# A change to a kernel

A Trainium2 kernel in raw Bass. Each change is traced through the code before it is run; then its result is given, and at the end why.

## The inputs

From the reference program:

~~~python
kernel_name = 'mk_decoder_preln_d1_seqx_r4_ac3cd5'
~~~

The reference program's inputs, by name, type and shape:

~~~text
x: float32 [4, 512, 512]
fside_BxS2xS2_0: float32 [4, 512, 512]
ctx_1024: float32 [4, 512, 256]
L0_attn_in_proj_w: float32 [2368, 512]
L0_attn_conv_w: float32 [1280, 4]
L0_attn_conv_b: float32 [1280]
L0_attn_dt_bias: float32 [64]
L0_attn_A_log: float32 [64]
L0_attn_D: float32 [64]
L0_attn_norm_w: float32 [1024]
L0_attn_out_proj_w: float32 [512, 1024]
L0_ffn_router_w: float32 [8, 512]
L0_ffn_gate_w: float32 [8, 1024, 512]
L0_ffn_up_w: float32 [8, 1024, 512]
L0_ffn_down_w: float32 [8, 512, 1024]
~~~

## The kernel

This version passes the check below. Parts that the changes do not touch are left out, as marked.

~~~python
from contextlib import ExitStack
import concourse.bass as bass
from concourse import mybir
F32 = mybir.dt.float32
BF16 = mybir.dt.bfloat16
ALU = mybir.AluOpType
ACT = mybir.ActivationFunctionType
AX = mybir.AxisListType
P = 128
B, L, D = 4, 512, 512
TT = L // P
KD = D // P
DIN, HEADS, HD, N, CHUNK, KC = 1024, 64, 16, 128, 64, 4
CONV = DIN + 2 * N
PROJ = DIN + CONV + HEADS
NCC = CONV // P
NX = DIN // P
# ... lines 18 to 22 left out
E, I = 8, 1024
# ... lines 24 to 26 left out
NT = B * TT
PAIR = 2
PIECES = 12
# ... lines 30 to 35 left out
CONSTS = 22
class Count:
    def __init__(self, ctx, nc, name, per):
        self.sem, self.per = ctx.enter_context(nc.semaphore(name)), per
    def at(self, i, k):
        return i * self.per + (self.per + k)
    def before(self, i, k):
        return i * self.per + k
class Own:
    def __init__(self, count, eng, i):
        self.c, self.eng, self.i, self.n = count, eng, i, 0
    def link(self, ins):
        self.n += 1
        ins.then_inc(self.c.sem, 1)
        self.eng.wait_ge(self.c.sem, self.c.at(self.i, self.n))
    def close(self):
        assert self.n <= self.c.per, self.n
        if self.n < self.c.per:
            self.eng.sem_inc(self.c.sem, self.c.per - self.n)
def decoder_layer(nc, x, guw, guwT, dnw, dnwT, winT, conv_w, conv_b, dt_bias, a_log, d_skip,
                  norm_w, woutT, rwT, gateT, upT, downT, out):
    x2_dram = nc.dram_tensor("x2_dram", [B, P, TT, D], F32, kind="Internal").ap()
    zh_dram = nc.dram_tensor("zh_dram", [B, TT, P, KD, P], BF16, kind="Internal").ap()
    zl_dram = nc.dram_tensor("zl_dram", [B, TT, P, KD, P], BF16, kind="Internal").ap()
    wt_dram = nc.dram_tensor("wt_dram", [B, P, E * TT], F32, kind="Internal").ap()
# ... lines 61 to 63 left out
def first_pass(nc, x, guw, guwT, dnw, dnwT, winT, conv_w, conv_b, dt_bias, a_log, d_skip,
               norm_w, woutT, rwT, x2_dram, zh_dram, zl_dram, wt_dram):
    with ExitStack() as ctx:
        def sb(name, shape, dt=F32):
            return ctx.enter_context(nc.sbuf_tensor(name, shape, dt))
        def sem(name):
            return ctx.enter_context(nc.semaphore(name))
        counts = []
        def count(name, per):
            counts.append(Count(ctx, nc, name, per))
            return counts[-1]
        ps = ctx.enter_context(nc.psum_tensor("ps", [P, 8, 512], F32))
        win_h = sb("win_h", [P, KD, PROJ], BF16)
        win_l = sb("win_l", [P, KD, PROJ], BF16)
        wout_h = sb("wout_h", [P, NX, D], BF16)
        wout_l = sb("wout_l", [P, NX, D], BF16)
# ... lines 80 to 83 left out
        alog_bc = sb("alog_bc", [P, HEADS])
        expa_bc = sb("expa_bc", [P, HEADS])
        dcol = sb("dcol", [P, NX])
        nw = sb("nw", [P, NX])
# ... lines 88 to 106 left out
        xin = sb("xin", [P, TT, D])
# ... lines 108 to 118 left out
        big = sb("big", [P, 3 * TT * DIN])
# ... lines 120 to 129 left out
        S = sb("S", [P, DIN])
        edec = sb("edec", [P, 2, TT, HEADS])
        cdec = sb("cdec", [P, 2, TT, HEADS])
        gm = sb("gm", [P, TT, CHUNK])
        scr = sb("scr", [P, 6656])
        bh = scr[:, 0:512].bitcast(BF16).rearrange("p (b t h) -> p b t h", b=2, t=CHUNK)
        bl = scr[:, 512:1024].bitcast(BF16).rearrange("p (b t h) -> p b t h", b=2, t=CHUNK)
        mu = scr[:, 2048:4096].bitcast(BF16).rearrange("p (s b c t h) -> p s b c t h", s=2, b=2, c=2, t=CHUNK)
        xdd = scr[:, 4096:5120]
        y = scr[:, 5120:6144]
        junk = scr[:, 6144:6656].bitcast(BF16)
        hth = scr[:, 0:1024].bitcast(BF16).rearrange("p (b k t) -> p b k t", b=2, k=NX)
        htl = scr[:, 1024:2048].bitcast(BF16).rearrange("p (b k t) -> p b k t", b=2, k=NX)
        qxT = scr[:, 0:1024].bitcast(BF16).rearrange("p (k t) -> p k t", k=KD)
        qwT = scr[:, 1024:2048].bitcast(BF16).rearrange("p (k t) -> p k t", k=KD)
        wnat = scr[:, 2048:4096].rearrange("p (t d) -> p t d", t=TT)
        w2nat = scr[:, 2048:3072].rearrange("p (t d) -> p t d", t=TT)
        w2Tr = scr[:, 3072:4096].rearrange("p (t d) -> p t d", t=2)
        wTr = scr[:, 4096:6144].rearrange("p (t d) -> p t d", t=TT)
        qx = scr[:, 4096:5120].bitcast(BF16).rearrange("p (t d) -> p t d", t=TT)
        qw = scr[:, 5120:6144].bitcast(BF16).rearrange("p (t d) -> p t d", t=TT)
        wscb = scr[:, 6144:6656]
# ... lines 152 to 161 left out
        hq = sb("hq", [P, 2, D])
        sg = sb("sg", [P, 2, IQ])
        av = zn[:, :, 0:IQ]
        eu = [v.rearrange("p (t h) -> p t h", t=CHUNK) for v in (scr[:, 1024:1536], scr[:, 1536:2048], hq[:, 0, :])]
# ... lines 166 to 170 left out
        lg = sb("lg", [P, TT, E])
        pe_ = sb("pe_", [P, TT, E])
        pr = sb("pr", [P, TT, E])
        gt = scr[:, 4096:4352].rearrange("p (t a b) -> p t a b", t=TT, a=E)
        eq = scr[:, 4352:4608].rearrange("p (t a b) -> p t a b", t=TT, a=E)
        sums = sb("sums", [P, TT])
# ... lines 177 to 186 stand in the diff
        s_wl = sem("s_wl")
        s_expa = sem("s_expa")
        s_pass = sem("s_pass")
        ldx = count("ldx", 16)
        ldc = count("ldc", 16)
# ... lines 192 to 212 left out
        xt = count("xt", NX + 1)
        xta = count("xta", NX + 1)
        xtd = count("xtd", NX)
# ... lines 216 to 220 left out
        ecd = count("ecd", 2)
# ... lines 222 to 226 left out
        bhi = count("bhi", U)
# ... lines 228 to 232 left out
        mr = count("mr", U)
        xhr = count("xhr", TT)
        xlr = count("xlr", TT)
        yd = count("yd", U)
        xddr = count("xddr", TT)
# ... lines 238 to 243 stand in the diff
        hgr = count("hgr", TT)
        sqr = count("sqr", TT)
        ht = count("ht", 2 * TT)
        hh = count("hh", 2 * TT)
# ... lines 248 to 268 left out
        t3f = count("t3f", TT)
        t3h = count("t3h", TT)
        t3l = count("t3l", TT)
        lgp = count("lgp", TT)
# ... lines 273 to 281 stand in the diff
                    if what == "x":
                        take_x(i + 1, j)
                    else:
                        put_out(i, j)
            scan(B - 1)
            for j in range(QSTEPS):
                put_out(B - 1, j)
# ... lines 289 to 304 stand in the diff
                sp.wait_ge(znr.sem, znr.before(i, 2 * TT))
                sp.sem_inc(s_pass, 1)
                sp.dma_start(xc[:], x[i]).then_inc(ldc.sem, 16)
                if more:
                    sp.wait_ge(t1.sem, t1.at(i, TT))
                    sp.sem_inc(s_pass, 1)
                    sp.dma_start(xin[:], x[i + 1]).then_inc(ldx.sem, 16)
# ... lines 312 to 322 left out
                sp.dma_start(x2_dram[i], xc[:]).then_inc(stx.sem, 16)
                for tt in range(TT):
                    sp.wait_ge(t3l.sem, t3l.at(i, tt + 1))
                    sp.sem_inc(s_pass, 1)
                    sp.dma_start(zh_dram[i, tt], z3h[:, tt % 2]).then_inc(stz[tt % 2].sem, 16)
                    sp.dma_start(zl_dram[i, tt], z3l[:, tt % 2]).then_inc(stz[tt % 2].sem, 16)
                sp.wait_ge(wtr.sem, wtr.at(i, 1))
                sp.sem_inc(s_pass, 1)
                sp.dma_start(wt_dram[i], wt[:].rearrange("p e t -> p (e t)")).then_inc(stw.sem, 16)
            with sp.Fori(0, B - 1) as i:
                row(i, True)
            row(B - 1, False)
            for c in (stx, stz[0], stz[1], stw):
                sp.wait_ge(c.sem, c.per * (B + 1))
        @block.gpsimd
        def _(pool):
            for c in counts:
                pool.sem_inc(c.sem, c.per)
            done = [0]
            def step(ins):
                done[0] += 1
                ins.then_inc(s_const, 1)
                pool.wait_ge(s_const, done[0])
            def select(view, op, fill, pattern, mult):
                step(nc.gpsimd.affine_select(out=view, in_=view, compare_op=op, fill=fill, base=0,
                                             pattern=pattern, channel_multiplier=mult))
# ... lines 349 to 353 left out
            select(tie[:], ALU.is_gt, 0.0, [[1, E], [-1, E]], 0)
            step(nc.gpsimd.memset(in_a[0:CHUNK, :], 1.0))
            step(nc.gpsimd.memset(in_b[CHUNK:P, :], 1.0))
            for h in (0, CHUNK):
                r = slice(h, h + CHUNK)
# ... lines 359 to 362 left out
            assert done[0] == CONSTS
            pool.wait_ge(s_small, 7 * 16)
            def scan(i):
                pool.wait_ge(x2r.sem, x2r.before(i, TT))
                pool.wait_ge(wtr.sem, wtr.before(i, 1))
                def low(u):
# ... lines 369 to 371 left out
                    nc.gpsimd.tensor_tensor(
                        bl[:, u % 2], dal[:, tt, q * UH:(q + 1) * UH].unsqueeze(1).to_broadcast([P, CHUNK, UH]),
                        upto[:], ALU.mult).then_inc(blo.sem, 1)
                def to_end(tt):
                    if tt:
                        pool.wait_ge(sn.sem, sn.at(i, 4 * tt))
                    nc.gpsimd.tensor_tensor(
                        xdd[:].rearrange("p (h d) -> p h d", h=HEADS),
                        xdt[:, tt, :].rearrange("p (h d) -> p h d", h=HEADS),
                        edec[:, 1, tt, :].unsqueeze(2).to_broadcast([P, HEADS, HD]),
                        ALU.mult).then_inc(xddr.sem, 1)
                def gated(tt):
# ... lines 384 to 397 stand in the diff
                to_end(0)
                for u in range(U):
# ... lines 400 to 406 stand in the diff
                    if q == 6 and tt + 1 < TT:
                        to_end(tt + 1)
                gated(TT - 1)
            with pool.Fori(0, B) as i:
# ... lines 411 to 424 stand in the diff
                    act.wait_ge(pj.sem, pj.at(i, n + 1))
                    if n >= 2:
                        act.wait_ge(cv.sem, cv.at(i, n - 1))
                        act.wait_ge(act_x.sem, act_x.at(i, n - 1))
                    nc.scalar.activation(xraw[:, n % 2, KC - 1:], ps[:, 2 + n % 2, :], ACT.Copy)
                    nc.scalar.activation(cacc[:, n % 2, :], ps[:, 2 + n % 2, :], ACT.Identity,
                                         bias=cb[:, cc:cc + 1],
                                         scale=cw[:, cc, KC - 1:KC]).then_inc(raw.sem, 1)
# ... lines 433 to 436 left out
                def back(j):
                    act.wait_ge(xt.sem, xt.at(i, j + 1))
                    if j == 0:
                        nc.scalar.activation(btok[:], ps[:, 0, :].rearrange("p (t c) -> p t c", t=TT),
                                             ACT.Copy).then_inc(xta.sem, 1)
                    else:
                        nc.scalar.activation(xall[:, j - 1, :], xall[:, j - 1, :], ACT.Identity,
                                             scale=dcol[:, j - 1:j]).then_inc(xta.sem, 1)
                if j == 0:
# ... lines 446 to 449 left out
                    for tt in range(TT):
                        act.wait_ge(t1.sem, t1.at(i, tt + 1))
                        nc.scalar.activation(xnh[:, :, tt * P:(tt + 1) * P],
                                             ps[:, tt % 2, :].rearrange("p (k t) -> p k t", k=KD),
                                             ACT.Copy).then_inc(t1h.sem, 1)
                elif j <= NCC:
                    n = j - 1
                    conv_in(n)
                    if n == 1:
                        act.wait_ge(v_in.sem, v_in.at(i, 1))
                        own = Own(own_a, act, i)
                        own.link(nc.scalar.activation(dte[:], dta[:], ACT.Exp, scale=-1.0))
# ... lines 462 to 464 left out
                        nc.scalar.activation(edec[:].rearrange("p c t h -> p (c t h)"), ps[:, 4, :],
                                             ACT.Exp).then_inc(ecd.sem, 1)
                    if n == 2:
                        act.wait_ge(cum.sem, cum.at(i, 2))
                        nc.scalar.activation(cdec[:].rearrange("p c t h -> p (c t h)"), ps[:, 4, :],
                                             ACT.Exp).then_inc(ecd.sem, 1)
# ... lines 471 to 481 left out
            def scan(i):
# ... lines 483 to 488 left out
                def gate_out(g):
                    act.wait_ge(gate_p.sem, gate_p.at(i, g + 1))
                    nc.scalar.activation(gs[:, g // 2, (g % 2) * 512:(g % 2 + 1) * 512], ps[:, 5, :],
                                         ACT.Copy).then_inc(gate_e.sem, 1)
# ... lines 493 to 495 left out
                def decays(u):
# ... lines 497 to 499 left out
                    nc.scalar.activation(eu[u % 3].rearrange("p t h -> p (t h)"), ps[:, u % 2, :],
                                         ACT.Exp).then_inc(ex.sem, 1)
# ... lines 502 to 509 left out
                def x_high(tt):
                    if tt >= 2:
                        act.wait_ge(yd.sem, yd.at(i, (tt - 1) * UPT))
                    nc.scalar.activation(xsp[:, tt % 2, 0, :], xdt[:, tt, :], ACT.Copy).then_inc(xhr.sem, 1)
                act.wait_ge(x2r.sem, x2r.before(i, TT))
                act.wait_ge(t3.sem, t3.before(i, TT))
                act.wait_ge(xtd.sem, xtd.at(i, NX))
# ... lines 517 to 538 left out
            def put_out(i, j):
# ... lines 540 to 544 left out
                if j < TT:
# ... lines 546 to 548 left out
                    for g in (2 * j, 2 * j + 1):
# ... lines 550 to 552 left out
                        nc.scalar.activation(hth[:, g // 2 % 2, (g % 2) * 4:(g % 2) * 4 + 4, :],
                                             ps[:, 5 + g % 2, :].rearrange("p (k t) -> p k t", k=4),
                                             ACT.Copy).then_inc(hh.sem, 1)
# ... lines 556 to 562 left out
                elif j in (7, 12):
# ... lines 564 to 566 left out
                    nc.scalar.activation(wscb, ps[:, 7, :], ACT.Copy).then_inc(wsb.sem, 1)
                elif j in (8, 13):
                    for g in range(2 * TT):
# ... lines 570 to 574 left out
                        nc.scalar.activation(dst, src, ACT.Copy).then_inc(qc.sem, 1)
# ... lines 576 to 582 left out
                elif j == 16:
                    for tt in range(TT):
# ... lines 585 to 587 left out
                        nc.scalar.activation(zTf[:], ps[:, 5 + tt % 2, :].rearrange("p (k t) -> p k t", k=KD),
                                             ACT.Copy).then_inc(t3f.sem, 1)
                        if tt < 2:
                            act.wait_ge(stz[tt].sem, stz[tt].before(i, 64))
                        else:
                            act.wait_ge(stz[tt % 2].sem, stz[tt % 2].at(i, 32))
                        nc.scalar.activation(z3h[:, tt % 2], ps[:, 5 + tt % 2, :].rearrange("p (k t) -> p k t", k=KD),
                                             ACT.Copy).then_inc(t3h.sem, 1)
# ... lines 596 to 618 stand in the diff
                link(nc.vector.reciprocal(r0[:], d[:]))
                link(nc.vector.tensor_tensor(r1[:], r0[:], r0[:], ALU.mult))
                link(nc.vector.tensor_tensor(r1[:], r1[:], v[:], ALU.mult))
                link(nc.vector.tensor_scalar(r1[:], r1[:], -0.5, 1.5, ALU.mult, ALU.add))
                link(nc.vector.tensor_tensor(r[:], r1[:], r0[:], ALU.mult))
            def norm(link, src, dst, m, v, d, r, var, std, k, ready):
# ... lines 625 to 633 left out
                for tt in range(TT):
                    nc.vector.tensor_scalar(dst[:, tt, :], src[:, tt, :], m[:, tt, 0:1], r[:, tt:tt + 1],
                                            ALU.subtract, ALU.mult).then_inc(ready.sem, 1)
            owns = {}
            def take_x(i, j):
# ... lines 639 to 641 left out
                def conv(n):
                    cc = (n + NX) if n < 2 else n - 2
                    dve.wait_ge(raw.sem, raw.at(i, n + 1))
                    for j in range(KC - 1):
                        ins = nc.vector.scalar_tensor_tensor(
                            out=cacc[:, n % 2, :], in0=xraw[:, n % 2, j:j + L], scalar=cw[:, cc, j:j + 1],
                            in1=cacc[:, n % 2, :], op0=ALU.mult, op1=ALU.add)
# ... lines 649 to 651 left out
                def back(j):
                    dve.wait_ge(xt.sem, xt.at(i, j + 1))
                    h = P // HD
                    for tt in range(TT):
                        ins = nc.vector.tensor_tensor(
                            xdt[:, tt, (j - 1) * P:j * P].rearrange("p (h d) -> p h d", h=h),
                            ps[:, j % 2, tt * P:(tt + 1) * P].rearrange("p (h d) -> p h d", h=h),
                            dt[:, tt, (j - 1) * h:j * h].unsqueeze(2).to_broadcast([P, h, HD]), ALU.mult)
                    ins.then_inc(xtd.sem, 1)
                if j == 0:
                    dve.wait_ge(hgr.sem, hgr.before(i, TT))
                    dve.wait_ge(su.sem, su.before(i, 4 * TT))
                    dve.wait_ge(ldx.sem, ldx.at(i, 16))
                    norm(link, xin, xin, mvx, vex, sdx, rsx, var_x, std_x, std_x.at(i, 1), zxr)
                    for tt in range(TT):
                        dve.wait_ge(t1h.sem, t1h.at(i, tt + 1))
                        nc.vector.tensor_tensor(xnl[:, :, tt * P:(tt + 1) * P],
                                                ps[:, tt % 2, :].rearrange("p (k t) -> p k t", k=KD),
                                                xnh[:, :, tt * P:(tt + 1) * P], ALU.subtract).then_inc(t1l.sem, 1)
                elif j <= NCC:
                    n = j - 1
                    if n == 1:
# ... lines 674 to 676 left out
                        nc.vector.scalar_tensor_tensor(out=dta[:], in0=dtv[:], scalar=-1.0, in1=dtv[:],
                                                       op0=ALU.mult, op1=ALU.max).then_inc(v_in.sem, 1)
# ... lines 679 to 681 left out
                        link(nc.vector.scalar_tensor_tensor(
                            out=da[:], in0=dt[:], scalar=-1.0,
                            in1=expa_bc[:].unsqueeze(1).to_broadcast([P, TT, HEADS]),
                            op0=ALU.mult, op1=ALU.mult))
                        link(nc.vector.tensor_copy(dah[:], da[:]))
                        nc.vector.tensor_tensor(dal[:], da[:], dah[:], ALU.subtract).then_inc(dar.sem, 1)
                    conv(n)
                    if n == 3:
                        dve.wait_ge(gp.sem, gp.at(i, 1))
                        nc.vector.tensor_tensor(gm[:], ps[:, 4, 0:TT * CHUNK].rearrange("p (t c) -> p t c", t=TT),
                                                gmask[:].unsqueeze(1).to_broadcast([P, TT, CHUNK]),
                                                ALU.mult).then_inc(gmr.sem, 1)
                    if n >= 5:
                        back(n - 4)
                elif j == NCC + 1:
                    back(NX - 2)
                    back(NX - 1)
                elif j == NCC + 2:
                    back(NX)
                    owns["x"].close()
            def scan(i):
                owns["v"] = Own(own_v, dve, i)
                link = owns["v"].link
                def high(u):
# ... lines 706 to 708 left out
                    nc.vector.tensor_tensor(
                        bh[:, u % 2], dah[:, tt, q * UH:(q + 1) * UH].unsqueeze(1).to_broadcast([P, CHUNK, UH]),
                        upto[:], ALU.mult).then_inc(bhi.sem, 1)
                def product(u):
                    dve.wait_ge(ex.sem, ex.at(i, u + 1))
                    nc.vector.tensor_tensor(eu[u % 3], eu[u % 3],
                                            gm[:, u // UPT, :].unsqueeze(2).to_broadcast([P, CHUNK, UH]),
                                            ALU.mult).then_inc(prd.sem, 1)
                def low(u):
                    dve.wait_ge(mhr.sem, mhr.at(i, u + 1))
                    for c in range(2):
                        r = slice(c * CHUNK, (c + 1) * CHUNK)
                        ins = nc.vector.tensor_tensor(mu[r, 1, u % 2, c], eu[u % 3][r], mu[r, 0, u % 2, c],
                                                      ALU.subtract)
                    ins.then_inc(mr.sem, 1)
                def heads(ap):
# ... lines 725 to 734 stand in the diff
                def from_state(tt):
                    if tt:
                        dve.wait_ge(hgr.sem, hgr.at(i, tt))
                    nc.vector.tensor_tensor(
                        heads(y), heads(ps[:, 6:8, :].rearrange("p a b -> p (a b)")),
                        edec[:, 0, tt, :].unsqueeze(2).to_broadcast([P, HEADS, HD]), ALU.mult).then_inc(ysc.sem, 1)
                def combine(tt, a):
                    dve.wait_ge(ysc.sem, ysc.at(i, tt + 1))
                    dve.wait_ge(yd.sem, yd.at(i, tt * UPT + (a + 1) * UPT // 2))
                    half = y[:, a * 512:(a + 1) * 512]
                    nc.vector.tensor_tensor(half, half, ps[:, 2 + a, :], ALU.add).then_inc(yc.sem, 1)
                dve.wait_ge(x2r.sem, x2r.before(i, TT))
                nc.vector.memset(S[:], 0.0).then_inc(s0.sem, 1)
# ... lines 748 to 771 left out
            def put_out(i, j):
# ... lines 773 to 775 left out
                w = IQ if lin else D
                src, wn, wr = (av, w2nat, w2Tr) if lin else (zn[:], wnat, wTr)
                def add_x1(tt):
                    dve.wait_ge(op.sem, op.at(i, tt + 1))
                    nc.vector.scalar_tensor_tensor(out=xc[:, tt, :], in0=ps[:, 7, :],
                                                   scalar=rs[:, tt:tt + 1], in1=xc[:, tt, :],
                                                   op0=ALU.mult, op1=ALU.add).then_inc(x1r.sem, 1)
                if j < TT:
                    for g in (2 * j, 2 * j + 1):
                        dve.wait_ge(hh.sem, hh.at(i, g + 1))
                        half = slice((g % 2) * 4, (g % 2) * 4 + 4)
                        nc.vector.tensor_tensor(htl[:, g // 2 % 2, half, :],
                                                ps[:, 5 + g % 2, :].rearrange("p (k t) -> p k t", k=4),
                                                hth[:, g // 2 % 2, half, :], ALU.subtract).then_inc(hl.sem, 1)
# ... lines 790 to 800 left out
                elif j in (5, 10):
# ... lines 802 to 813 left out
                    nc.vector.scalar_tensor_tensor(out=ra[:, 0:n], in0=axm[:, 0:n], scalar=QEPS, in1=ra[:, 0:n],
                                                   op0=ALU.max, op1=ALU.mult).then_inc(rat.sem, 1)
# ... lines 816 to 821 left out
                elif j in (6, 11):
# ... lines 823 to 830 left out
                    nc.vector.tensor_scalar(wsc[:], wsc[:], QEPS, 1.0 / QMAX, ALU.max,
                                            ALU.mult).then_inc(wsr.sem, 1)
                elif j in (7, 12):
# ... lines 834 to 846 left out
                    for v, r, q, t in both:
                        nc.vector.tensor_scalar(q[:, t, 0:w], v[:, t, :], MAGIC, None,
                                                ALU.subtract).then_inc(qr.sem, 1)
                elif j in (9, 14):
                    dve.wait_ge(wsb.sem, wsb.at(i, lin + 1))
                    for tt in range(TT):
# ... lines 853 to 855 left out
                        if lin == 0:
# ... lines 857 to 860 left out
                            nc.vector.scalar_tensor_tensor(out=h, in0=bank, scalar=xsc[:, tt:tt + 1],
                                                           in1=wscb, op0=ALU.mult, op1=ALU.mult).then_inc(hr.sem, 1)
                            dve.wait_ge(sgr.sem, sgr.at(i, tt + 1))
                            nc.vector.tensor_tensor(av[:, tt, :], sg[:, tt % 2, :], hq[:, tt % 2, IQ:],
                                                    ALU.mult).then_inc(ar.sem, 1)
                        else:
                            link(nc.vector.scalar_tensor_tensor(out=h, in0=bank,
                                                                scalar=xsc[:, tt:tt + 1], in1=wscb,
                                                                op0=ALU.mult, op1=ALU.mult))
# ... lines 870 to 873 left out
                elif j == 16:
                    for tt in range(TT):
                        dve.wait_ge(t3h.sem, t3h.at(i, tt + 1))
                        nc.vector.tensor_tensor(z3l[:, tt % 2], ps[:, 5 + tt % 2, :].rearrange("p (k t) -> p k t", k=KD),
                                                z3h[:, tt % 2], ALU.subtract).then_inc(t3l.sem, 1)
                elif j == 17:
                    dve.wait_ge(lgp.sem, lgp.at(i, TT))
                    link(nc.vector.tensor_copy(lg[:], ps[:, 7, 0:TT * E].rearrange("p (t e) -> p t e", t=TT)))
                    link(nc.vector.tensor_reduce(mx[:], lg[:], AX.X, ALU.max))
                    ex8 = [P, TT, E]
                    nc.vector.tensor_tensor(lg[:], lg[:], mx[:].unsqueeze(2).to_broadcast(ex8),
                                            ALU.subtract).then_inc(lgi.sem, 1)
# ... lines 886 to 888 left out
                    link(nc.vector.tensor_tensor(pr[:], pe_[:], sums[:].unsqueeze(2).to_broadcast(ex8), ALU.mult))
                    for tt in range(TT):
                        pj_, pi_ = (pr[:, tt].unsqueeze(1).to_broadcast([P, E, E]),
                                    pr[:, tt].unsqueeze(2).to_broadcast([P, E, E]))
# ... lines 893 to 895 left out
                    link(nc.vector.tensor_tensor(eq, eq, tie[:].unsqueeze(1).to_broadcast([P, TT, E, E]), ALU.mult))
                    link(nc.vector.tensor_tensor(gt, gt, eq, ALU.add))
                    link(nc.vector.tensor_tensor(gt, gt, pr[:].unsqueeze(2).to_broadcast([P, TT, E, E]), ALU.mult))
                    link(nc.vector.tensor_reduce(mass[:], gt, AX.X, ALU.add))
                    dve.wait_ge(stw.sem, stw.before(i, 16))
                    link(nc.vector.tensor_scalar(keep[:], mass[:], TOP_P, None, ALU.is_le))
# ... lines 902 to 913 stand in the diff
                return nc.tensor.matmul(dst, wl, mh, start=False, stop=last)
            def take_x(i, j):
                def proj(n):
                    c0 = DIN + ((n + NX) if n < 2 else n - 2) * P
# ... lines 918 to 921 left out
                    for k in range(KD):
                        ins = mm3(ps[:, 2 + n % 2, :], win_h[:, k, c0:c0 + P], win_l[:, k, c0:c0 + P],
# ... lines 924 to 939 left out
                if j == 0:
                    pe.wait_ge(su.sem, su.before(i, 4 * TT))
                    pe.wait_ge(hgr.sem, hgr.before(i, TT))
                    for tt in range(TT):
# ... lines 944 to 946 left out
                        for k in range(KD):
                            ins = nc.tensor.transpose(ps[:, tt % 2, k * P:(k + 1) * P],
                                                      xin[:, tt, k * P:(k + 1) * P], ident[:])
                        ins.then_inc(t1.sem, 1)
                elif j <= NCC:
# ... lines 952 to 967 left out
                    if n == 2:
                        pe.wait_ge(ecd.sem, ecd.at(i, 1))
# ... lines 970 to 973 left out
                    if n == 3:
                        pe.wait_ge(act_x.sem, act_x.at(i, 2))
                        pe.wait_ge(ecd.sem, ecd.at(i, 2))
# ... lines 977 to 988 left out
            def scan(i):
# ... lines 990 to 1025 left out
                def from_state(tt, c):
# ... lines 1027 to 1037 left out
                    ins.then_inc(yo.sem, 1)
# ... lines 1039 to 1046 left out
                pe.wait_ge(xtd.sem, xtd.at(i, NX))
                pe.wait_ge(xta.sem, xta.at(i, NX + 1))
# ... lines 1049 to 1064 left out
            def put_out(i, j):
# ... lines 1066 to 1147 left out
                elif j == 16:
                    for tt in range(TT):
                        pe.wait_ge(znr.sem, znr.at(i, TT + tt + 1))
                        if tt >= 2:
                            pe.wait_ge(t3l.sem, t3l.at(i, tt - 1))
                        for k in range(KD):
                            ins = nc.tensor.transpose(ps[:, 5 + tt % 2, k * P:(k + 1) * P],
                                                      zn[:, tt, k * P:(k + 1) * P], ident[:])
                        ins.then_inc(t3.sem, 1)
# ... lines 1157 to 1163 stand in the diff
        def sb(name, shape, dt=F32):
            return ctx.enter_context(nc.sbuf_tensor(name, shape, dt))
        def sem(name):
            return ctx.enter_context(nc.semaphore(name))
        counts = []
        def count(name, per):
            counts.append(Count(ctx, nc, name, per))
            return counts[-1]
        pp = ctx.enter_context(nc.psum_tensor("pp", [P, 8, 512], F32))
        acc = sb("acc", [P, NT, D])
        zh = sb("zh", [P, B, TT, KD, P], BF16)
        zl = sb("zl", [P, B, TT, KD, P], BF16)
        wts = sb("wts", [P, B, E, TT])
        wcur = sb("wcur", [P, 2, B, TT])
        guh = sb("guh", [P, PAIR, 2, KD, I], BF16)
        gul = sb("gul", [P, PAIR, 2, KD, I], BF16)
        dnh = sb("dnh", [P, PAIR, IC, D], BF16)
        dnl = sb("dnl", [P, PAIR, IC, D], BF16)
        stage = sb("stage", [P, 2, I])
        sgl = sb("sgl", [P, 2, L])
# ... lines 1184 to 1190 stand in the diff
        wh = count("wh", PAIR * PIECES)
        wo = count("wo", PAIR * PIECES)
        gu = count("gu", STEPS * IC)
        sgr = count("sg_ready", STEPS * IC)
        hm = count("hm", STEPS * IC)
# ... lines 1196 to 1198 left out
        ad = count("ad", STEPS * TT)
        wc = count("wc", PAIR)
        block = ctx.enter_context(nc.Block())
        def piece(expert, n):
            if n < 2 * KD:
                return (gateT if n < KD else upT)[expert, (n % KD) * P:(n % KD + 1) * P, :]
            k = 2 * (n - 2 * KD)
            return downT[expert, k * P:(k + 2) * P, :].rearrange("(k p) n -> p k n", p=P)
        def place(hi, par, n):
            if n < 2 * KD:
                return (guh if hi else gul)[:, par, n // KD, n % KD, :]
            k = 2 * (n - 2 * KD)
# ... lines 1211 to 1254 stand in the diff
                    act.wait_ge(hm.sem, hm.at(i, n + 1))
                    if c:
                        act.wait_ge(dn.sem, dn.at(i, TT * step))
                    nc.scalar.activation(hhi[:, slot(step, c), :], hf[:, n % 2, :], ACT.Copy).then_inc(hh.sem, 1)
                for step in range(STEPS):
                    par, tb = divmod(step, B)
                    for c in range(IC):
# ... lines 1262 to 1268 left out
                        if c in AFTER:
                            m = par * PIECES + tb * 3 + AFTER.index(c)
                            act.wait_ge(wl[m % 2].sem, wl[m % 2].at(i, 16 * (m // 2 + 1)))
                            if tb == 0:
                                act.wait_ge(dn.sem, dn.at(i, TT * step))
                            nc.scalar.activation(place(True, 1 - par, m % PIECES), stage[:, m % 2, :],
                                                 ACT.Copy).then_inc(wh.sem, 1)
        @block.vector
# ... lines 1277 to 1285 stand in the diff
                    nc.vector.tensor_copy(wcur[:, par], wts[:, :, bass.ds(i * PAIR + par, 1), :].rearrange(
                        "p b e t -> p b (e t)")).then_inc(wc.sem, 1)
                def low(step, c):
                    n = step * IC + c
                    dve.wait_ge(hh.sem, hh.at(i, n + 1))
                    nc.vector.tensor_tensor(hlo[:, slot(step, c), :], hf[:, n % 2, :], hhi[:, slot(step, c), :],
# ... lines 1292 to 1297 stand in the diff
                        nc.vector.scalar_tensor_tensor(out=a, in0=pp[:, 4 + tt, :], scalar=wcur[:, par, tb, tt:tt + 1],
                                                       in1=a, op0=ALU.mult, op1=ALU.add).then_inc(ad.sem, 1)
                dve.wait_ge(wc.sem, wc.at(i, PAIR))
                for step in range(STEPS):
                    par, tb = divmod(step, B)
                    for c in range(IC):
# ... lines 1304 to 1307 left out
                        nc.vector.tensor_tensor(hf[:, n % 2, :], sgl[:, n % 2, :], pp[:, 2 + n % 2, :],
                                                ALU.mult).then_inc(hm.sem, 1)
# ... lines 1310 to 1315 left out
                        if c in AFTER:
                            m = par * PIECES + tb * 3 + AFTER.index(c)
                            dve.wait_ge(wh.sem, wh.at(i, m + 1))
                            nc.vector.tensor_tensor(place(False, 1 - par, m % PIECES), stage[:, m % 2, :],
                                                    place(True, 1 - par, m % PIECES),
                                                    ALU.subtract).then_inc(wo.sem, 1)
# ... lines 1322 to 1334 stand in the diff
                            w = slice(c * P, (c + 1) * P)
                            dst = pp[:, 2 * j + n % 2, :]
                            nc.tensor.matmul(dst, guh[:, par, j, k, w], zh[:, tb, :, k, :], start=(k == 0), stop=False)
                            nc.tensor.matmul(dst, guh[:, par, j, k, w], zl[:, tb, :, k, :], start=False, stop=False)
                            ins = nc.tensor.matmul(dst, gul[:, par, j, k, w], zh[:, tb, :, k, :], start=False,
                                                   stop=(k == KD - 1))
                    ins.then_inc(gu.sem, 1)
# ... lines 1342 to 1347 stand in the diff
                        for c in range(IC):
                            s = slot(step, c)
                            dst = pp[:, 4 + tt, :]
                            nc.tensor.matmul(dst, hhi[:, s, t], dnh[:, par, c, :], start=(c == 0), stop=False)
                            nc.tensor.matmul(dst, hhi[:, s, t], dnl[:, par, c, :], start=False, stop=False)
                            ins = nc.tensor.matmul(dst, hlo[:, s, t], dnh[:, par, c, :], start=False,
# ... lines 1354 to 1362 left out
def kernel(**inputs):
# ... lines 1364 to 1369 left out
    def rows(v):
        return v.reshape(1, -1)
# ... lines 1372 to 1375 left out
    arrays = {
# ... lines 1377 to 1381 left out
        "winT": a["in_proj_w"].T,
        "conv_w": a["conv_w"].reshape(NCC, P, KC).transpose(1, 0, 2),
        "conv_b": a["conv_b"].reshape(NCC, P).T,
        "dt_bias": rows(a["dt_bias"]),
        "a_log": rows(a["A_log"]),
        "d_skip": np.repeat(a["D"], HD).reshape(NX, P).T,
        "norm_w": a["norm_w"].reshape(NX, P).T,
# ... lines 1389 to 1402 left out
~~~

## The check

Each version is built for the chip and then run in the instruction-level simulator with its race detector on. The run must end, and the outputs must be finite and agree with the reference within bounds. A version can fail by a data race, a semaphore race, a deadlock, NaN or inf, wrong values, a read of memory that it has not written, or a refusal by the build. The simulator fills memory that was never written with NaN and refuses most reads of bytes that still belong to an earlier tile. The race detector takes semaphore waits and drains, with what follows from them, as order. Queue order serves between TensorE's matmuls and transposes, except in the row-tile case below; on another engine it does not order a compute instruction's write after an earlier compute instruction's read, whatever the distance. It also counts as data races, when nothing orders them, two engines on one PSUM bank and 32-partition quadrant, reads included; two matmuls from different row tiles of one tiling mode into one bank and quadrant; and two Pool instructions in which different Q7 cores both read or both write the same 16 partitions, the cores being counted from each operand's start partition. A wait on an engine's compute instruction covers its earlier compute instructions. Most reads of SBUF or PSUM bytes last written under another tensor's name are refused, padding included.

## Change 1, to the kernel above

~~~diff
--- before.py
+++ after.py
@@ -177,10 +177,9 @@
         mass = sb("mass", [P, TT, E])
         keep = sb("keep", [P, TT, E])
         wt = sb("wt", [P, E, TT])
-        s_win = sem("s_win")
+        s_win = [sem(f"s_win{k}") for k in range(KD)]
         s_wsplit = sem("s_wsplit")
         s_wout = sem("s_wout")
-        s_wsc = sem("s_wsc")
         s_small = sem("s_small")
         s_const = sem("s_const")
         s_wh = sem("s_wh")
@@ -238,6 +237,7 @@
         yo = count("yo", 2 * TT)
         sn = count("sn", 4 * TT)
         su = count("su", 4 * TT)
+        sdr = count("sdr", 2 * TT)
         s0 = count("s0", 1)
         ysc = count("ysc", TT)
         yc = count("yc", 2 * TT)
@@ -273,9 +273,12 @@
         lgi = count("lgi", 1)
         lge = count("lge", 1)
         wtr = count("wtr", 1)
-        def rows(eng, take_x, scan, put_out):
+        def rows(eng, take_x, scan, put_out, split_in, split_out):
             for j in range(XSTEPS):
                 take_x(0, j)
+                if j == 0:
+                    split_in()
+            split_out()
             with eng.Fori(0, B - 1) as i:
                 scan(i)
                 for what, j in MERGED:
@@ -289,16 +292,15 @@
         block = ctx.enter_context(nc.Block())
         @block.sync
         def _(sp):
-            sp.dma_start(big[:, 0:KD * PROJ].rearrange("p (k n) -> p k n", k=KD),
-                         winT.rearrange("(k p) n -> p k n", p=P)).then_inc(s_win, 16)
+            sp.dma_start(xin[:], x[0]).then_inc(ldx.sem, 16)
+            for k in range(KD):
+                sp.dma_start(big[:, k * PROJ:(k + 1) * PROJ], winT[k * P:(k + 1) * P, :]).then_inc(s_win[k], 16)
             for dst, src in ((rw[:], rwT), (cw[:], conv_w), (cb[:], conv_b), (nw[:], norm_w),
                              (dtb_bc[:], dt_bias.to_broadcast([P, HEADS])),
                              (alog_bc[:], a_log.to_broadcast([P, HEADS])),
                              (dcol[:], d_skip)):
                 sp.dma_start(dst, src).then_inc(s_small, 16)
-            sp.dma_start(xin[:], x[0]).then_inc(ldx.sem, 16)
-            sp.wait_ge(s_wl, 1)
-            sp.dma_start(big[:, 0:NX * D].rearrange("p (k n) -> p k n", k=NX),
+            sp.dma_start(scr[:, 0:NX * D].rearrange("p (k n) -> p k n", k=NX),
                          woutT.rearrange("(k p) n -> p k n", p=P)).then_inc(s_wout, 16)
             def row(i, more):
                 sp.wait_ge(stx.sem, stx.before(i, 16))
@@ -384,14 +386,20 @@
                     pool.wait_ge(yc.sem, yc.at(i, 2 * tt + 2))
                     pool.wait_ge(gate_s.sem, gate_s.at(i, tt + 1))
                     nc.gpsimd.tensor_tensor(gs[:, tt, :], y[:], gs[:, tt, :], ALU.mult).then_inc(hgr.sem, 1)
+                def state_decay(tt, c):
+                    pool.wait_ge(yo.sem, yo.at(i, 2 * tt + c + 1))
+                    v = S[:].rearrange("p (h d) -> p h d", h=HEADS)
+                    nc.gpsimd.tensor_tensor(v, v, cdec[:, c, tt, :].unsqueeze(2).to_broadcast([P, HEADS, HD]),
+                                            ALU.mult).then_inc(sdr.sem, 1)
                 def x_low(tt):
                     pool.wait_ge(xhr.sem, xhr.at(i, tt + 1))
                     nc.gpsimd.tensor_tensor(xsp[:, tt % 2, 1, :], xdt[:, tt, :], xsp[:, tt % 2, 0, :],
                                             ALU.subtract).then_inc(xlr.sem, 1)
+                pool.wait_ge(s_wl, KD + NX)
                 pool.wait_ge(dar.sem, dar.at(i, 1))
                 low(0)
                 low(1)
-                pool.wait_ge(ecd.sem, ecd.at(i, 1))
+                pool.wait_ge(ecd.sem, ecd.at(i, 2))
                 pool.wait_ge(xtd.sem, xtd.at(i, NX))
                 x_low(0)
                 low(2)
@@ -400,7 +408,9 @@
                     tt, q = divmod(u, UPT)
                     if u + 3 < U:
                         low(u + 3)
-                    if q == 3 and tt:
+                    if q in (0, 3):
+                        state_decay(tt, q // 3)
+                    if q == 2 and tt:
                         gated(tt - 1)
                     if q == 4 and tt + 1 < TT:
                         x_low(tt + 1)
@@ -411,14 +421,18 @@
                 scan(i)
         @block.scalar
         def _(act):
-            act.wait_ge(s_win, 16)
-            nc.scalar.activation(win_h[:].rearrange("p k n -> p (k n)"), big[:, 0:KD * PROJ],
-                                 ACT.Copy).then_inc(s_wh, 1)
-            act.wait_ge(s_small, 7 * 16)
-            nc.scalar.activation(expa_bc[:], alog_bc[:], ACT.Exp).then_inc(s_expa, 1)
-            act.wait_ge(s_wsc, NX)
-            nc.scalar.activation(wout_h[:].rearrange("p k n -> p (k n)"), big[:, 0:NX * D],
-                                 ACT.Copy).then_inc(s_wh, 1)
+            def split_in():
+                act.wait_ge(s_small, 7 * 16)
+                nc.scalar.activation(expa_bc[:], alog_bc[:], ACT.Exp).then_inc(s_expa, 1)
+                for k in range(KD):
+                    act.wait_ge(s_win[k], 16)
+                    nc.scalar.activation(win_h[:, k, :], big[:, k * PROJ:(k + 1) * PROJ],
+                                         ACT.Copy).then_inc(s_wh, 1)
+            def split_out():
+                act.wait_ge(s_wout, 16)
+                for k in range(NX):
+                    nc.scalar.activation(wout_h[:, k, :], scr[:, k * D:(k + 1) * D], ACT.Identity,
+                                         scale=nw[:, k:k + 1]).then_inc(s_wh, 1)
             def take_x(i, j):
                 def conv_in(n):
                     cc = (n + NX) if n < 2 else n - 2
@@ -596,23 +610,25 @@
                 elif j == 17:
                     act.wait_ge(lgi.sem, lgi.at(i, 1))
                     nc.scalar.activation(pe_[:], lg[:], ACT.Exp).then_inc(lge.sem, 1)
-            rows(act, take_x, scan, put_out)
+            rows(act, take_x, scan, put_out, split_in, split_out)
         @block.vector
         def _(dve):
             nc.vector.memset(xraw[:], 0.0).then_inc(s_wsplit, 1)
-            dve.wait_ge(s_wh, 1)
-            nc.vector.tensor_tensor(win_l[:].rearrange("p k n -> p (k n)"), big[:, 0:KD * PROJ],
-                                    win_h[:].rearrange("p k n -> p (k n)"), ALU.subtract).then_inc(s_wl, 1)
-            dve.wait_ge(s_small, 7 * 16)
-            dve.wait_ge(s_wout, 16)
-            for k in range(NX):
-                w = big[:, k * D:(k + 1) * D]
-                nc.vector.tensor_scalar(w, w, nw[:, k:k + 1], None, ALU.mult).then_inc(s_wsc, 1)
-            dve.wait_ge(s_wh, 2)
-            nc.vector.tensor_tensor(wout_l[:].rearrange("p k n -> p (k n)"), big[:, 0:NX * D],
-                                    wout_h[:].rearrange("p k n -> p (k n)"), ALU.subtract).then_inc(s_wl, 1)
-            dve.wait_ge(s_const, CONSTS)
-            dve.wait_ge(s_expa, 1)
+            def split_in():
+                for k in range(KD):
+                    dve.wait_ge(s_wh, k + 1)
+                    nc.vector.tensor_tensor(win_l[:, k, :], big[:, k * PROJ:(k + 1) * PROJ], win_h[:, k, :],
+                                            ALU.subtract).then_inc(s_wl, 1)
+                dve.wait_ge(s_const, CONSTS)
+                dve.wait_ge(s_small, 7 * 16)
+                dve.wait_ge(s_expa, 1)
+            def split_out():
+                for k in range(NX):
+                    dve.wait_ge(s_wh, KD + k + 1)
+                    nc.vector.scalar_tensor_tensor(out=wout_l[:, k, :], in0=scr[:, k * D:(k + 1) * D],
+                                                   scalar=nw[:, k:k + 1], in1=wout_h[:, k, :], op0=ALU.mult,
+                                                   op1=ALU.subtract).then_inc(s_wl, 1)
+                dve.wait_ge(s_wl, KD + NX)
             def inv_root(link, var, std, k, v, d, r):
                 nc.vector.tensor_copy(r0[:], v[:]).then_inc(var.sem, 1)
                 dve.wait_ge(std.sem, k)
@@ -725,10 +741,7 @@
                     return ap.rearrange("p (h d) -> p h d", h=HEADS)
                 def state(tt, c, a):
                     if a == 0:
-                        dve.wait_ge(yo.sem, yo.at(i, 2 * tt + c + 1))
-                        link(nc.vector.tensor_tensor(
-                            heads(S[:]), heads(S[:]),
-                            cdec[:, c, tt, :].unsqueeze(2).to_broadcast([P, HEADS, HD]), ALU.mult))
+                        dve.wait_ge(sdr.sem, sdr.at(i, 2 * tt + c + 1))
                     dve.wait_ge(sn.sem, sn.at(i, 4 * tt + 2 * c + a + 1))
                     half = S[:, a * 512:(a + 1) * 512]
                     nc.vector.tensor_tensor(half, half, ps[:, 4, :], ALU.add).then_inc(su.sem, 1)
@@ -902,12 +915,15 @@
                     nc.vector.tensor_tensor(wt[:].rearrange("p e t -> p t e"), pr[:], keep[:],
                                             ALU.mult).then_inc(wtr.sem, 1)
                     owns["v"].close()
-            rows(dve, take_x, scan, put_out)
+            rows(dve, take_x, scan, put_out, split_in, split_out)
         @block.tensor
         def _(pe):
             pe.wait_ge(s_const, CONSTS)
-            pe.wait_ge(s_small, 7 * 16)
-            pe.wait_ge(s_wl, 2)
+            def split_in():
+                pe.wait_ge(s_small, 7 * 16)
+                pe.wait_ge(s_wl, KD)
+            def split_out():
+                pe.wait_ge(s_wl, KD + NX)
             def mm3(dst, wh, wl, mh, ml, k, last):
                 nc.tensor.matmul(dst, wh, mh, start=(k == 0), stop=False)
                 nc.tensor.matmul(dst, wh, ml, start=False, stop=False)
@@ -1157,7 +1173,7 @@
                         if tt:
                             logits(tt - 1)
                     logits(TT - 1)
-            rows(pe, take_x, scan, put_out)
+            rows(pe, take_x, scan, put_out, split_in, split_out)
 def expert_pass(nc, gateT, upT, downT, x2_dram, zh_dram, zl_dram, wt_dram, out):
     STEPS = PAIR * B
     with ExitStack() as ctx:
@@ -1184,7 +1200,10 @@
         hf = sb("hf", [P, 2, L])
         hhi = sb("hhi", [P, IC + 1, L], BF16)
         hlo = sb("hlo", [P, IC + 1, L], BF16)
-        s_ld = sem("s_ld")
+        s_first = [sem(f"s_first{n}") for n in range(PIECES)]
+        s_z = [sem(f"s_z{b}") for b in range(B)]
+        s_x2 = [sem(f"s_x2_{b}") for b in range(B)]
+        s_wt = sem("s_wt")
         s_out = sem("s_out")
         s_pass = sem("s_pass2")
         wl = [count(f"wl{s}", 16 * PAIR * PIECES // 2) for s in range(2)]
@@ -1211,44 +1230,64 @@
             return (dnh if hi else dnl)[:, par, k:k + 2, :].rearrange("p k n -> p (k n)")
         def staged(n):
             return stage[:, n % 2, :] if n < 2 * KD else stage[:, n % 2, :].rearrange("p (k n) -> p k n", k=2)
+        def first(n):
+            if n < 6:
+                return acc[:, TT + 2 * n:TT + 2 * n + 2, :].rearrange("p a d -> p (a d)")
+            if n < 8:
+                return stage[:, n - 6, :]
+            half = (hhi if n < 10 else hlo)[:, 4 * (n % 2):4 * (n % 2) + 4, :]
+            return half.rearrange("p c t -> p (c t)").bitcast(F32)
         def slot(step, c):
             return (IC if step % 2 else 0) if c == 0 else c
         AFTER = (2, 4, 6)
         FIRST = PIECES
         @block.sync
         def _(sp):
+            def load_z(b):
+                sp.dma_start(zh[:, b], zh_dram[b].rearrange("t p k c -> p t k c")).then_inc(s_z[b], 16)
+                sp.dma_start(zl[:, b], zl_dram[b].rearrange("t p k c -> p t k c")).then_inc(s_z[b], 16)
+            def load_x2(b):
+                sp.dma_start(acc[:, b * TT:(b + 1) * TT, :], x2_dram[b]).then_inc(s_x2[b], 16)
             for n in range(PIECES):
-                if n >= 2:
-                    sp.wait_ge(wo.sem, wo.per - FIRST + n - 1)
-                sp.dma_start(staged(n), piece(0, n)).then_inc(wl[n % 2].sem, 16)
-                if n == 1:
-                    for b in range(B):
-                        sp.dma_start(zh[:, b], zh_dram[b].rearrange("t p k c -> p t k c")).then_inc(s_ld, 16)
-                        sp.dma_start(zl[:, b], zl_dram[b].rearrange("t p k c -> p t k c")).then_inc(s_ld, 16)
-                        sp.dma_start(acc[:, b * TT:(b + 1) * TT, :], x2_dram[b]).then_inc(s_ld, 16)
-                        sp.dma_start(wts[:, b].rearrange("p e t -> p (e t)"), wt_dram[b]).then_inc(s_ld, 16)
+                sp.dma_start(first(n) if n < 2 * KD else first(n).rearrange("p (k n) -> p k n", k=2),
+                             piece(0, n)).then_inc(s_first[n], 16)
+                if n == 2 * KD - 1:
+                    load_z(0)
+            for b in range(B):
+                sp.dma_start(wts[:, b].rearrange("p e t -> p (e t)"), wt_dram[b]).then_inc(s_wt, 16)
+            load_z(1)
+            load_x2(0)
+            load_z(2)
+            load_z(3)
+            sp.wait_ge(wo.sem, wo.per)
+            for b in range(1, B):
+                load_x2(b)
             with sp.Fori(0, E // PAIR) as i:
                 for n in range(PAIR * PIECES):
                     sp.wait_ge(wo.sem, wo.at(i, n - 1))
                     sp.sem_inc(s_pass, 1)
                     nxt = i * PAIR + 1 if n < PIECES else (i * PAIR + 2) % E
                     sp.dma_start(staged(n % PIECES), piece(nxt, n % PIECES)).then_inc(wl[n % 2].sem, 16)
-            sp.wait_ge(ad.sem, ad.per * (E // PAIR + 1))
             for b in range(B):
-                sp.dma_start(out[b], acc[:, b * TT:(b + 1) * TT, :]).then_inc(s_out, 16)
+                for tt in range(TT):
+                    if tt == 0 or b == B - 1:
+                        last = tt if b == B - 1 else TT - 1
+                        sp.wait_ge(ad.sem, ad.per * (E // PAIR + 1) - NT + b * TT + last + 1)
+                        t = slice(tt, tt + 1) if b == B - 1 else slice(0, TT)
+                        sp.dma_start(out[b, :, t, :], acc[:, b * TT + t.start:b * TT + t.stop, :]).then_inc(s_out, 16)
             for s in range(2):
                 sp.wait_ge(wl[s].sem, wl[s].per * (E // PAIR + 1))
-            sp.wait_ge(s_out, 16 * B)
+            sp.wait_ge(s_out, 16 * (B - 1 + TT))
         @block.gpsimd
         def _(pool):
             for c in counts:
-                less = {id(wl[0]): 16 * FIRST // 2, id(wl[1]): 16 * FIRST // 2, id(wh): FIRST, id(wo): FIRST}
+                less = {id(wh): FIRST, id(wo): FIRST}
                 pool.sem_inc(c.sem, c.per - less.get(id(c), 0))
         @block.scalar
         def _(act):
             for n in range(PIECES):
-                act.wait_ge(wl[n % 2].sem, wl[n % 2].per - 16 * FIRST // 2 + 16 * (n // 2 + 1))
-                nc.scalar.activation(place(True, 0, n), stage[:, n % 2, :], ACT.Copy).then_inc(wh.sem, 1)
+                act.wait_ge(s_first[n], 16)
+                nc.scalar.activation(place(True, 0, n), first(n), ACT.Copy).then_inc(wh.sem, 1)
             with act.Fori(0, E // PAIR) as i:
                 def high(step, c):
                     n = step * IC + c
@@ -1277,9 +1316,9 @@
         def _(dve):
             for n in range(PIECES):
                 dve.wait_ge(wh.sem, wh.per - FIRST + n + 1)
-                nc.vector.tensor_tensor(place(False, 0, n), stage[:, n % 2, :], place(True, 0, n),
+                nc.vector.tensor_tensor(place(False, 0, n), first(n), place(True, 0, n),
                                         ALU.subtract).then_inc(wo.sem, 1)
-            dve.wait_ge(s_ld, 16 * 4 * B)
+            dve.wait_ge(s_wt, 16 * B)
             with dve.Fori(0, E // PAIR) as i:
                 dve.wait_ge(ad.sem, ad.at(i, 0))
                 for par in range(PAIR):
@@ -1292,6 +1331,7 @@
                                             ALU.subtract).then_inc(hl.sem, 1)
                 def add(step):
                     par, tb = divmod(step, B)
+                    dve.wait_ge(s_x2[tb], 16)
                     for tt in range(TT):
                         dve.wait_ge(dn.sem, dn.at(i, step * TT + tt + 1))
                         a = acc[:, tb * TT + tt, :]
@@ -1322,13 +1362,14 @@
                 add(STEPS - 1)
         @block.tensor
         def _(pe):
-            pe.wait_ge(s_ld, 16 * 4 * B)
             with pe.Fori(0, E // PAIR) as i:
                 def gate_up(step, c):
                     par, tb = divmod(step, B)
                     n = step * IC + c
+                    if c == 0:
+                        pe.wait_ge(s_z[tb], 32)
                     if c == 0 and tb == 0:
-                        pe.wait_ge(wo.sem, wo.at(i, PIECES * par))
+                        pe.wait_ge(wo.sem, wo.at(i, PIECES * par - (PIECES - 2 * KD)))
                     pe.wait_ge(hm.sem, hm.at(i, n - 1))
                     for j in range(2):
                         for k in range(KD):
@@ -1342,6 +1383,8 @@
                 def down(step):
                     par, tb = divmod(step, B)
                     pe.wait_ge(hl.sem, hl.at(i, (step + 1) * IC))
+                    if tb == 0:
+                        pe.wait_ge(wo.sem, wo.at(i, PIECES * par))
                     for tt in range(TT):
                         pe.wait_ge(ad.sem, ad.at(i, step * TT + tt + 1 - TT))
                         t = slice(tt * P, (tt + 1) * P)
~~~

### Trace

1. The hunks, in order.
- `s_win` becomes four semaphores; `s_wsc` goes.
- New count `sdr`, per = 2·TT = 8.
- `rows` calls `split_in` after `take_x(0, 0)` and `split_out` after the last `take_x(0, j)`.
- SP: `xin` loads first; `winT` loads in four DMAs into `big`; `woutT` goes to `scr[:, 0:4096]`; `sp.wait_ge(s_wl, 1)` goes.
- Pool: new `state_decay` on `S` and `cdec` (`yo`, `sdr`); waits on `s_wl` 12 and `ecd` 2; `gated` moves to q = 2.
- ACT, DVE, PE: split per k; waits on `s_small`, `s_wl`, `s_wh` move.
- DVE `state`: the decay is replaced by a wait on `sdr`.
- Expert pass: `s_ld` splits into `s_z`, `s_x2`, `s_wt`, and `s_first` is new; `first(n)` stages in `acc`, `stage`, `hhi`, `hlo`; `wl` starts at full; `out` stores split; PE waits on `wo` change.

2. `winT` split. PROJ = 1024 + 1280 + 64 = 2368; 4·2368 = 9472 ≤ 12288 columns of `big`. Each DMA has its own semaphore. `s_wh` counts 1..4 on ACT, `s_wl` 1..4 on DVE; PE waits `s_wl` ≥ 4 before `proj`. Views of `big` written in j ≥ 1 follow PE work behind that wait. What ACT touches at j = 0 beyond `xnh` is left out.

3. `woutT` in `scr[0:4096]`. Does anything write these columns before `split_out` reads them? Printed `take_x` writes touch no `scr` view. Scan writers: DVE `bh` follows `dve.wait_ge(s_wl, KD + NX)`; Pool `bl` follows `pool.wait_ge(s_wl, KD + NX)`; ACT `eu[0..1]` follows PE matmuls behind `pe.wait_ge(s_wl, KD + NX)`, with the wait lines of `decays` left out. `s_wh` reaches 4 + 8 = 12 and `s_wl` 12, matching the waits. `nw` is covered by `s_small` in both `split_in`. The values are unchanged: hi = bf16(w·nw), lo = w·nw − hi. The staged `woutT` is in SBUF under the name `scr`.

4. Moved constants. DVE `take_x(0, 0)` needs `xin` (`ldx.at(0, 16)` = 32) and no `s_small` data in printed lines. PE j = 0 needs `ident`, covered by `s_const`. No cycle: ACT j = 0 needs only `t1` and the norm exchange.

5. `state_decay` counts. Rows give 8 calls per row (tt = 0..3, c = 0, 1), equal to `sdr.per`. `own_v` has fewer links and `close` makes up the rest with `sem_inc`. `cdec` is read after `ecd.at(i, 2)`. `S` and `cdec` both start at partition 0, so each Q7 core stays on its own partitions. Pool's write of `S` follows `yo.at(i, 2tt + c + 1)`, the same wait DVE used. On DVE the decay also stood behind DVE's earlier `su` additions and `memset`; on Pool it is behind them through PE's `from_state` waits (`s0`, `su`), which must precede PE's own read of `S`; those lines are left out. The add in `state` waits `sdr` for a = 0; a = 1 follows that wait in the same stream. The next row's `memset(S)` follows the last `sdr` wait. The next `cdec` write follows PE work behind `su.before(i, 4*TT)`, hence `sdr`.

6. Can Pool's order deadlock? UPT is left out; `q == 6` implies at least 7. `state_decay(tt, 0)` at q = 0 needs `yo` 2tt+1, which needs the previous tile's `su` and bank 6:8 freed by `ysc`, which needs `hgr.at(i, tt − 1)` from `gated(tt − 2)`, issued a tile earlier. `state_decay(tt, 1)` at q = 3 needs `yo` 2tt+2. DVE's `from_state(tt)` waits `hgr.at(i, tt)`; `gated(tt − 1)` now stands at q = 2, ahead of that decay. `low(u + 3)` is issued before each decay wait, so PE has three units in hand. The PE and DVE schedules are left out; printed lines show no cycle.

7. `first(n)` shapes. n = 0..5 take `acc` rows 4..15, two rows of 512 = 1024 floats each. n = 6, 7 take `stage`. n = 8..11 take four slots of 512 bf16 = 1024 floats, slots 0..7 of IC + 1, 4-byte aligned. Every read is under the name the DMA wrote. `load_x2(0)` writes rows 0..3, disjoint from staging. `load_x2(1..3)` follows `sp.wait_ge(wo.sem, wo.per)`: `wo` starts 24 − 12 = 12, twelve subtractions give 24, and each waited for ACT's `wh`.

8. Overwrite of `hhi` and `hlo`. `high(0, 0)` writes `hhi` slot 0 on ACT after `hm.at(0, 1)`, a DVE instruction issued after all twelve subtractions; a wait covers earlier ones, so pieces 8 and 9 are read. `low` writes `hlo` on DVE after `hh`, which comes from that `high`, so pieces 10 and 11 are covered by the same chain.

9. `wl` and `stage`. `wl.per` = 192; it now starts at 192, where it earlier started at 96 and gained 96. `wl.at(0, 16)` = 208 as before; final 192·5 matches. Loop DMA n = 0 waits `wo.at(0, −1)` = 23, but SP has already waited 24, so `stage` pieces 6 and 7 are free.

10. PE waits on `wo`. i = 0, par = 0: `wo.at(0, −4)` = 20 = 12 + 8, pieces 0..7, all of `guh`/`gul`. par = 1: `at(i, 8)`, m = 0..7. i = 1, par = 0: 48 − 4 = 44, m = 0..19, pieces 0..7 for par 0. `down` at tb = 0 waits 24, 36, 48: the full twelve. `wo` has one incrementing engine after the seed, so each value is unique. Pieces 8..11 were made in the previous step, so `down` cannot block them.

11. Is a weight overwritten while read? ACT's `place(True, 1 − par, …)` keeps its `dn.at(i, TT*step)` wait; unchanged. `s_z[tb]` ≥ 32 and `s_wt` ≥ 64 are full counts; `s_x2[tb]` ≥ 16 precedes each `add`. The Trainium skill, "DMA: Bandwidth & Descriptors", says only the full increment means the data landed; all these waits are full.

12. Stores. `ad.per` = 8·4 = 32, final 160. b = 0: 160 − 16 + 4 = 148; b = 1: 152; b = 2: 156; b = 3: 157..160. But the last iteration's final 16 adds are par = 1, tb = 0..3, so 148 is the last add on rows 0..3. Later adds touch other rows. Seven DMAs, `16 * (B - 1 + TT)` = 112. `out[b, :, t, :]` assumes the [B, P, TT, D] layout that `out[b]` ← `acc[:, 4 rows, :]` implies.

13. Weighing. No printed line gives a certain fault. The riskiest new access is Pool's in-place write of `S`, closed by `pool.wait_ge(yo.sem, …)` before and `dve.wait_ge(sdr.sem, …)` after, with the link to `su` unseen; next is the reuse of `scr`, closed by the `s_wl` 12 waits. Residual risk is a race or deadlock in the omitted scan schedule. The forecast is a pass.

Verdict before the run: it passes the check (chance of passing: 70 in 100).

### Result

The version passed the check.

## Why change 1 passed

A near version failed with a data race:

~~~text
RaceCondition: Single-core race (core 0)
WRITE(scr) without proper synchronization with prior op READ(scr) which is DVE instruction #98, but this WRITE is only synchronized with DVE instructions through #89.
Prior Instruction I-1938 : DVE TensorScalarPtr wait:S[s_wh]>=5 out=[dt.bfloat16@wout_l_set:[[4096, 128], [1, 512]]] in=[dt.float32@scr_set:[[6656, 128], [1, 512]], dt.float32@nw_set:[[8, 128], [1, 1]], dt.bfloat16@wout_h_set:[[4096, 128], [1, 512]]] op0=AluOpType.mult reverse0=False op1=AluOpType.subtract reverse1=False apply_transpose=False is_tensor_scalar_addr=False is_scalar_tensor_tensor=True is_tensor_tensor_scan=False negate_second_output=False  update:S[s_wl]++1
[cut]
~~~

From that version to this one:

~~~diff
--- before.py
+++ after.py
@@ -629,4 +629,5 @@
                                                    scalar=nw[:, k:k + 1], in1=wout_h[:, k, :], op0=ALU.mult,
                                                    op1=ALU.subtract).then_inc(s_wl, 1)
+                dve.wait_ge(s_wl, KD + NX)
             def inv_root(link, var, std, k, v, d, r):
                 nc.vector.tensor_copy(r0[:], v[:]).then_inc(var.sem, 1)
@@ -1369,5 +1370,5 @@
                         pe.wait_ge(s_z[tb], 32)
                     if c == 0 and tb == 0:
-                        pe.wait_ge(wo.sem, wo.at(i, PIECES * par))
+                        pe.wait_ge(wo.sem, wo.at(i, PIECES * par - (PIECES - 2 * KD)))
                     pe.wait_ge(hm.sem, hm.at(i, n - 1))
                     for j in range(2):
@@ -1383,4 +1384,6 @@
                     par, tb = divmod(step, B)
                     pe.wait_ge(hl.sem, hl.at(i, (step + 1) * IC))
+                    if tb == 0:
+                        pe.wait_ge(wo.sem, wo.at(i, PIECES * par))
                     for tt in range(TT):
                         pe.wait_ge(ad.sem, ad.at(i, step * TT + tt + 1 - TT))
~~~

The change loads `woutT` into `scr[:, 0:NX * D]`, columns 0 to 4095, which the scan reuses as `bh` (0:512), `bl`, `eu` and `mu`. DVE's `split_out` reads `scr[:, k * D:(k + 1) * D]`, and DVE's `high(u)` later writes `bh[:, u % 2]` into the bytes of k = 0. The check's rule: off TensorE, queue order does not order a compute instruction's write after an earlier compute instruction's read, whatever the distance. `dve.wait_ge(s_wl, KD + NX)` supplies the order: 4 + 8 = 12 increments, the last on the k = 7 read. Pool has `pool.wait_ge(s_wl, KD + NX)` before `bl`, and PE the same wait in its `split_out`.

The near version lacked the DVE wait. Its message names the prior read I-1938, `wait:S[s_wh]>=5`, 512 columns of `scr` into `wout_l`: k = 0, since KD + 0 + 1 = 5. That read is DVE #98, while the write is synchronized only through #89. The writer is cut off; it is likely DVE's first `bh` write.

The earlier kernel staged `woutT` in `big`, so `scr` had no such reader. The Trainium skill, "VectorE: DVE Perf Modes", measures a same-engine read-after-write hazard; for write-after-read it does not say, and the chip is not run.

The trace in hindsight. One detail of step 10 is false: with `m = par * PIECES + tb * 3 + AFTER.index(c)`, only pieces 9 to 11 are made in the previous step (tb = 3), and piece 8 is made at tb = 2; its conclusion stands. Step 3 decided it: it listed scan writers of `scr` per engine, omitting `mu` (2048:4096, whose printed DVE write follows the same wait), and closed `bh` with `dve.wait_ge(s_wl, KD + NX)`, the line the near version lacked, though step 13 ranked it below Pool's write of `S`. Steps 2, 3 (`decays`), 5 and 6 rested on left-out lines, and step 12 on an inferred layout of `out`. The pass settles, for the simulator, the order of `state_decay` after the `su` additions and the absence of a deadlock in the scan schedule.

To carry over. When a change stages weights in a scratch buffer that later code reuses under other views, list every later writer of those bytes, the reading engine included, and find for each a wait or an explicit drain that covers the last staged read; outside TensorE the check does not let the queue order a compute instruction's write after an earlier compute instruction's read.
